# A change to a kernel

A Trainium2 kernel in raw Bass. Each change is traced through the code before it is run; then its result is given, and at the end why.

## The inputs

From the reference program:

~~~python
kernel_name = 'mk_prb_d2_jaxref_r4_36f51a'
~~~

The reference program's inputs, by name, type and shape:

~~~text
L0_attn_x: float32 [1, 2048, 512]
L0_attn_wq: float32 [512, 512]
L0_attn_wk: float32 [512, 128]
L0_attn_wv: float32 [512, 128]
L0_attn_wo: float32 [512, 512]
L0_ffn_W_up: float32 [2048, 512]
L0_ffn_W_gate: float32 [2048, 512]
L0_ffn_W_down: float32 [512, 2048]
L1_attn_Wq: float32 [512, 512]
L1_attn_bq: float32 [512]
L1_attn_Wk: float32 [512, 512]
L1_attn_bk: float32 [512]
L1_attn_Wv: float32 [512, 512]
L1_attn_bv: float32 [512]
L1_attn_Wg: float32 [512, 512]
L1_attn_bg: float32 [512]
L1_ffn_Wa: float32 [512, 1536]
L1_ffn_Wp: float32 [512, 512]
L1_ffn_w_std: float32 [16]
L1_ffn_w_rec: float32 [16]
~~~

## The kernel

This version passes the check below. Parts that the changes do not touch are left out, as marked.

~~~python
from contextlib import ExitStack
import numpy as np
import concourse.bass as bass
from concourse import mybir
F32 = mybir.dt.float32
F32R = mybir.dt.float32r
BF16 = mybir.dt.bfloat16
ALU = mybir.AluOpType
ACT = mybir.ActivationFunctionType
AX = mybir.AxisListType
P = 128
TOK = 2048
DIM = 512
KT = DIM // P
EXPERT = 2048
QT = TOK // P
CH = 512
NCH = TOK // CH
TPC = CH // P
# ... lines 20 to 26 left out
def chunk(c):
    return slice(c * CH, (c + 1) * CH)
# ... lines 29 to 75 left out
def product(pe, out, wh, wl, xh, xl):
    for k in range(KT):
        pe.matmul(out, wh(k), xh(k), start=k == 0, stop=False)
        pe.matmul(out, wh(k), xl(k), start=False, stop=False)
        mm = pe.matmul(out, wl(k), xh(k), start=False, stop=k == KT - 1)
    return mm
# ... lines 82 to 86 left out
def project0(nc, keep, A, X, xh, xl, ones_mean, eps, D):
    with ExitStack() as ctx:
        def sb(n, shape, dt=F32):
            return ctx.enter_context(nc.sbuf_tensor(f"p0_{n}", shape, dt))
        def psum(n, shape):
            return ctx.enter_context(nc.psum_tensor(f"p0_{n}", shape, F32))
        def sem(n):
            return keep.enter_context(nc.semaphore(f"p0_{n}"))
        COLS = QK0 + P
        PIECE = 1024
        NO = 3
# ... lines 98 to 100 left out
        wh, wl = sb("wh", [P, KT, COLS], F32R), sb("wl", [P, KT, COLS], F32R)
# ... lines 102 to 107 left out
        v_sb = [sb(f"v{i}", [P, 8, TPC, 32]) for i in range(2)]
# ... lines 109 to 113 left out
        S = {n: sem(n) for n in LN_SEMS}
        S["x_in"] = [sem(f"x_in{c}") for c in range(NCH)]
        w_in = [sem(f"w_in{k}") for k in range(KT)]
        w_high, w_low = sem("w_high"), sem("w_low")
# ... lines 118 to 123 left out
        low_done = sem("low_done")
        out_done = [sem(f"out_done{i}") for i in range(NO)]
        v_ones = sem("v_ones")
        v_done = sem("v_done")
        v_staged = sem("v_staged")
        v_out = [sem(f"v_out{i}") for i in range(2)]
# ... lines 130 to 132 left out
        tiles = [(c, j) for c in range(NCH) for j in range(5)]
# ... lines 134 to 147 left out
        def _(sp):
            def load_rope(c):
                sp.dma_start(rope[c % 2][:, :, :], D["rope"][:, :, chunk(c)]).then_inc(rope_in[c % 2], 16)
            for c in range(NCH):
                sp.dma_start(X[:, :, chunk(c)], D["x"].rearrange("(k p) n -> p k n", p=P)[:, :, chunk(c)])\
                    .then_inc(S["x_in"][c], 16)
                for k in ([2 * c, 2 * c + 1] if c < 2 else []):
                    if k >= 2:
                        sp.wait_ge(w_low, k - 1)
                    sp.dma_start(w_raw[k % 2][:, :], D["w0"][k * P:(k + 1) * P, :]).then_inc(w_in[k], 16)
                if c == 0:
                    sp.dma_start(sign[:, :], D["sign"]).then_inc(sign_in, 16)
                if c < 2:
                    load_rope(c)
            for n, (c, j) in enumerate(tiles):
                b = n % NO
                sp.wait_ge(low_done, n + 1)
# ... lines 165 to 173 left out
                if j == 4:
                    if c + 2 < NCH:
                        load_rope(c + 2)
                    sp.wait_ge(v_staged, c + 1)
                    sp.dma_start(D["v0"].rearrange("j p f -> p j f")[:, :, c * TPC * 32:(c + 1) * TPC * 32],
                                 v_sb[c % 2][:, :, :, :].rearrange("p j t w -> p j (t w)")).then_inc(v_out[c % 2], 16)
            for b in range(NO):
                sp.wait_ge(out_done[b], count[b])
            for b in range(2):
                sp.wait_ge(v_out[b], 16 * NCH // 2)
        @block.gpsimd
        def _(pool):
            for b in range(2):
                last = pool.memset(v_sb[b][:, :, :, 16:32], 1.0)
            last.then_inc(v_ones, 1)
            for n in range(len(tiles)):
                pool.wait_ge(high_done, n + 1)
                pool.tensor_tensor(ol[n % NO][:, :], rot[n % 2][:, :], oh[n % NO][:, :].bitcast(F32),
                                   ALU.subtract).then_inc(low_done, 1)
        @block.tensor
        def _(pe):
            L = [layernorm_steps(c, X, xh, xl, xc, sq, std, rstd, mean, var, ones_mean, eps, S) for c in range(NCH)]
            def project_pair(c, p):
# ... lines 197 to 199 left out
                for i in range(2):
                    cols = slice((2 * p + i) * P, (2 * p + i + 1) * P)
# ... lines 202 to 206 left out
            pe.wait_ge(w_low, KT)
            for c in range(NCH):
                if c + 1 < NCH:
                    L[c + 1]["mean"](pe)
                pe.wait_ge(S["low"], c + 1)
# ... lines 212 to 216 left out
                if c > 0:
                    pe.wait_ge(v_staged, c)
                for t in range(TPC):
                    cols = slice(c * CH + t * P, c * CH + (t + 1) * P)
# ... lines 221 to 224 left out
        def _(act):
# ... lines 226 to 235 left out
            def high(n):
# ... lines 237 to 239 left out
                act.activation(oh[n % NO][:, :], rot[n % 2][:, :], ACT.Copy).then_inc(high_done, 1)
# ... lines 241 to 243 left out
            for k in range(KT):
                act.wait_ge(w_in[k], 16)
                act.activation(wh[:, k, :], w_raw[k % 2][:, :], ACT.Copy).then_inc(w_high, 1)
# ... lines 247 to 270 left out
            assert n_abs == n_pieces
        @block.vector
        def _(dve):
            L = [layernorm_steps(c, X, xh, xl, xc, sq, std, rstd, mean, var, ones_mean, eps, S) for c in range(NCH)]
            def rotate(c, p):
# ... lines 276 to 284 left out
                if p < 2:
# ... lines 286 to 288 left out
                    outs = ((0, ALU.subtract), (2, ALU.add))
# ... lines 290 to 294 left out
                for i, (q, op) in enumerate(outs):
                    m = 5 * c + 2 * p + i
                    if m >= 2:
                        dve.wait_ge(low_done, m - 1)
                    dve.tensor_tensor(rot[m % 2][:, :], prod[:, q, :], prod[:, q + 1, :], op).then_inc(rotated, 1)
            L[0]["centre"](dve)
            for k in range(KT):
                dve.wait_ge(w_high, k + 1)
                dve.tensor_tensor(wl[:, k, :], w_raw[k % 2][:, :], wh[:, k, :].bitcast(F32), ALU.subtract)\
                    .then_inc(w_low, 1)
                if k == 0:
                    L[0]["scale"](dve)
                if k == 2:
                    L[0]["low"](dve)
            dve.wait_ge(sign_in, 16)
            dve.wait_ge(v_ones, 1)
            for c in range(NCH):
# ... lines 312 to 318 left out
                if more:
                    L[c + 1]["low"](dve)
                rotate(c, 2)
                dve.wait_ge(v_done, c + 1)
                if c >= 2:
                    dve.wait_ge(v_out[c % 2], 16)
                dve.tensor_copy(v_sb[c % 2][:, :, :, 0:16],
                                ps_v[:, :, :].rearrange("p t (j d) -> p j t d", j=8)).then_inc(v_staged, 1)
# ... lines 327 to 333 stand in the diff
FLIP_EARLY = EARLY_STEP + 3
FLIP_LATE = 2
LATE_CHUNK_STEP = PASS2_STEPS.index((NCH - 1, 0))
def attention(nc, keep, sems, name, cfg, q_d, k_d, v_d, o_d, m_d, neg_ident, band, block_ident, block_band):
    HG, KH, VH, DH, VW, SCALE = (cfg[k] for k in ("HG", "KH", "VH", "DH", "VW", "SCALE"))
# ... lines 339 to 352 stand in the diff
        def psum(n, shape):
            return ctx.enter_context(nc.psum_tensor(f"{name}_{n}", shape, F32))
        def sem(n):
            return reused(nc, keep, sems, f"attn_{n}")
        q_st = [sb(f"q{i}", [P, HG, TOK], F32R) for i in range(3)]
        k_st = [sb(f"k{i}", [P, KH, TOK], F32R) for i in range(3)]
        v_st = [sb(f"v{i}", [P, VH, QT, VW]) for i in range(3)]
        ex = [sb(f"ex{i}", [P, 2, CH]) for i in range(NE)]
        o_sb = [sb(f"o{i}", [P, CH]) for i in range(2)]
        junk = [sb(f"junk{i}", [P, CH]) for i in range(NB)]
        mx_part = sb("mx_part", [P, HG, QT, NCH])
        mx_early = sb("mx_early", [P, HG, EARLY_TILES])
        mx_late = sb("mx_late", [P, HG, TPC])
        rows = {True: [sb(f"rows_early{i}", [HG * EARLY_TILES, P], F32R) for i in range(2)],
                False: [sb(f"rows_late{i}", [HG * TPC, P], F32R) for i in range(2)]}
        ps_s = [psum(f"ps_s{i}", [P, 2, CH]) for i in range(2)]
        ps_o = psum("ps_o", [P, CH])
        ps_1 = [psum(f"ps_1{i}", [P, CH]) for i in range(NB)]
        cleared = sem("cleared")
        blank = sem("blank")
        part_init = sem("part_init")
        landed = [sem(f"landed{i}") for i in range(3)]
        scores1 = sem("scores1")
# ... lines 376 to 387 left out
        def first_col(c, t):
            return max(0, t - TPC * c) * P
        def bank1(entry, first=False):
            if entry >= NB or first:
                return entry % NB if not first else (entry + ENTRIES) % NB, entry - NB
            return entry, max(e for e in range(ENTRIES) if e % NB == entry) - ENTRIES
        def over_slots(eng, slot):
            turns = (GROUPS - 2) // 3
            with eng.Fori(0, turns) as turn:
                for s in range(3):
                    slot(turn, s)
            for s in range(2):
# ... lines 400 to 417 stand in the diff
                sp.wait_ge(taken1, use + 1)
                sp.sem_inc(sp_passed, 1)
                if not isinstance(use, int):
                    sp.wait_ge(rows_in[n], g * 16 + DMA0)
                    sp.sem_inc(sp_passed, 1)
                for part in range(2):
# ... lines 424 to 426 left out
                sp.dma_start(q_st[set_][96:98, :, cols].bitcast(F32),
                             m_d[n].rearrange("s (h i) q -> s h (i q)", h=HG)).then_inc(rows_in[n], 16)
            def store(g, c):
                b = c % 2
                sp.wait_ge(staged, g * NCH + (c + 1 + STAGED0))
                sp.sem_inc(sp_passed, 1)
                sp.dma_start(o_d[g, :, c * CH:(c + 1) * CH], o_sb[b][:, :]).then_inc(stored[b], 16)
# ... lines 434 to 441 stand in the diff
                g, set_ = turn * 3 + s, s % 3
                if loads:
                    sp.wait_ge(pv_done, g * STEPS + PV0)
                    sp.sem_inc(sp_passed, 1)
                    load(turn, s + 2, (s + 2) % 3)
                put_rows(g, set_, False, g * ENTRIES + (FIRST + (0 if last else FLIP_LATE * HG)))
                for c in range(NCH - 1):
                    store(g, c)
                if not last:
                    put_rows(g + 1, (s + 1) % 3, True, g * ENTRIES + (FIRST + (FLIP_EARLY + 1) * HG + 1))
                store(g, NCH - 1)
            over_slots(sp, slot)
            for b in range(2):
                sp.wait_ge(stored[b], 16 * NCH // 2 * GROUPS + DMA0)
# ... lines 456 to 463 stand in the diff
        @block.scalar
        def _(act):
            act.sem_inc(exp_done, EXP0)
            def slot(turn, s, last=False, loads=True):
                g = turn * 3 + s
                unit = 0
                for n, (c, t) in enumerate(PASS2_STEPS):
                    off = first_col(c, t)
                    for pair in range(PAIRS):
                        act.wait_ge(scores2, g * UNITS + unit + 1)
                        if pair == 0:
                            act.wait_ge(pv_done, g * STEPS + n + 1 - NE // PAIRS + PV0)
                        act.activation(ex[unit % NE][:, :, off:CH], ps_s[unit % 2][:, :, off:CH], ACT.Exp,
                                       scale=SCALE).then_inc(exp_done, 1)
                        unit += 1
            over_slots(act, slot)
# ... lines 480 to 486 stand in the diff
                    pe.wait_ge(taken1, base + (before + 1))
                pe.matmul(ps_1[bank][:, 0:w], q_st[set_][0:96, h, i * P:(i + 1) * P],
                          k_st[set_][0:96, h % KH, kc * CH:kc * CH + w], start=True, stop=True)\
                    .then_inc(scores1, 1)
            def flip(base, entry, count, early, first=False):
# ... lines 492 to 494 left out
                bank, before = bank1(entry, first)
                pe.wait_ge(taken1, base + (before + 1))
                pe.matmul(ps_1[bank][0:k, 0:P], m[:, :, :].rearrange("p h i -> p (h i)"),
                          neg_ident[:, :], start=True, stop=True).then_inc(scores1, 1)
            def times_v(g, set_, n, par):
# ... lines 500 to 502 left out
                if t == 0:
                    pe.wait_ge(staged, g * NCH + (c + STAGED0))
                for h in range(HG):
                    mm = pe.matmul(ps_o[h * CT:h * CT + VW, off:CH], v_st[set_][:, h % VH, t, :],
                                   ex[(n * PAIRS + h // 2) % NE][:, h % 2, off:CH],
# ... lines 508 to 516 stand in the diff
                base, entry = g * ENTRIES + FIRST, 0
# ... lines 518 to 524 stand in the diff
                        pe.wait_ge(rows_in[1], g * 16 + (16 + DMA0))
                    off = first_col(c, t)
                    for pair in range(PAIRS):
                        unit = n * PAIRS + pair
                        pe.wait_ge(exp_done, g * UNITS + (unit - 1) + EXP0)
                        for h in range(2):
                            mm = pe.matmul(ps_s[unit % 2][:, h, off:CH], k_st[set_][:, (2 * pair + h) % KH, t * P:(t + 1) * P],
                                           q_st[set_][:, 2 * pair + h, c * CH + off:(c + 1) * CH],
                                           start=True, stop=t < TPC * c)
                            if t >= TPC * c:
                                mm = pe.matmul(ps_s[unit % 2][:, h, off:off + P], block_ident[:, :], block_band[:, :],
                                               start=False, stop=True)
                        mm.then_inc(scores2, 1)
# ... lines 538 to 550 stand in the diff
                        entry += 1
                times_v(g, set_, STEPS - 1, NCH - 1)
            over_slots(pe, slot)
# ... lines 554 to 567 stand in the diff
                                                 scalar=NEG, op0=ALU.add, op1=ALU.max, accum_out=out)\
                            .then_inc(taken1, 1)
                    else:
                        dve.tensor_reduce(out, bank, AX.X, ALU.max).then_inc(taken1, 1)
            def whole_max(base, entry, early):
                tiles = slice(0, EARLY_TILES) if early else slice(EARLY_TILES, QT)
                dve.wait_ge(taken1, base + entry)
                dve.tensor_reduce((mx_early if early else mx_late)[:, :, :], mx_part[:, :, tiles, :], AX.X, ALU.max)\
                    .then_inc(part_max, 1)
            def take_rows(base, entry, g, early, first=False):
                n = 0 if early else 1
                high, low = rows[early]
                bank = ps_1[bank1(entry, first)[0]][0:high.shape[0], 0:P]
                dve.wait_ge(scores1, base + (entry + 1))
                if not isinstance(g, int) or g > 0 or not early:
                    dve.wait_ge(rows_out[n], g * 32 + DMA0)
                dve.tensor_copy(high[:, :], bank).then_inc(row_high, 1)
                dve.wait_ge(row_high, g * 2 + (n + 1))
                dve.tensor_tensor(low[:, :], bank, high[:, :].bitcast(F32), ALU.subtract).then_inc(taken1, 1)
            def stage(g, c):
# ... lines 588 to 595 stand in the diff
            take_rows(FIRST, -1, 0, True, True)
            def slot(turn, s, last=False, loads=True):
                g = turn * 3 + s
                base, entry = g * ENTRIES + FIRST, 0
                for n, (c, t) in enumerate(PASS2_STEPS):
                    if n == FLIP_LATE:
# ... lines 602 to 608 stand in the diff
                        if n == STEPS - 1:
                            whole_max(base, entry, False)
                    if n == FLIP_EARLY and not last:
                        take_rows(base, entry, g + 1, True)
                        entry += 1
                    if n > 0 and t == 0:
# ... lines 615 to 617 left out
def ternary_mlp(nc, keep, A, X, xh, xl, ones, D):
    with ExitStack() as ctx:
        def sb(n, shape, dt=F32):
            return ctx.enter_context(nc.sbuf_tensor(f"mlp_{n}", shape, dt))
        def psum(n, shape):
            return ctx.enter_context(nc.psum_tensor(f"mlp_{n}", shape, F32))
        def sem(n):
            return keep.enter_context(nc.semaphore(f"mlp_{n}"))
# ... lines 626 to 649 left out
        low_done = sem("low_done")
# ... lines 651 to 657 left out
        def _(sp):
            views = [D["wup"].rearrange("(k p) e -> p k e", p=P), D["wgate"].rearrange("(k p) e -> p k e", p=P)]
            def load(q, done):
                for i in range(3):
                    sp.wait_ge(quantised, done + i)
                    sp.sem_inc(passed_sp, 1)
                    src = views[i][:, :, bass.ds(q * CH, CH)] if i < 2 else \
                        D["wdown"][bass.ds(q * CH, CH), :].rearrange("(e p) d -> p e d", p=P)
                    sp.dma_start(raw[i][:, :, :], src).then_inc(raw_in[i], 16)
# ... lines 667 to 673 left out
        def _(pe):
# ... lines 675 to 677 left out
            def up_gate(q, b, c, e):
                n = c * ET + e
                cols = slice(e * P, (e + 1) * P)
# ... lines 681 to 687 left out
            def down(q, b, c, e):
                n = c * ET + e
                pe.wait_ge(low_done, q * STEPS_Q + (n + 1 + LEAD))
                if e == 0:
                    pe.wait_ge(y_taken, q * NCH + (c + LEAD))
                for m in range(KT):
                    cols = slice(m * P, (m + 1) * P)
# ... lines 695 to 708 left out
        def _(act):
            act.sem_inc(silu_done, LEAD)
            act.wait_ge(scale, 4)
            with act.Fori(0, QUARTERS // 2) as it:
                for b in range(2):
                    q = it * 2 + b
                    for n in range(STEPS_Q):
# ... lines 716 to 722 left out
                        act.activation(hh[n % 2][:, :], hid[n % 2][:, :], ACT.Copy).then_inc(high_done, 1)
        @block.vector
        def _(dve):
# ... lines 726 to 744 left out
            def add_chunk(q, c):
                dve.wait_ge(down_done, q * STEPS_Q + ((c + 1) * ET + LEAD))
                for m in range(KT):
                    last = dve.scalar_tensor_tensor(out=X[:, m, chunk(c)], in0=ps_y[:, m, :], scalar=out_scale[:, 0:1],
                                                    in1=X[:, m, chunk(c)], op0=ALU.mult, op1=ALU.add)
                last.then_inc(y_taken, 1)
            for i in range(3):
                quantise(0, i, 16, i)
            with dve.Fori(0, QUARTERS // 2) as it:
                for b in range(2):
                    q = it * 2 + b
                    for n in range(STEPS_Q):
# ... lines 757 to 760 left out
                        dve.wait_ge(low_done, q * STEPS_Q + (n + LEAD))
# ... lines 762 to 764 left out
                        dve.tensor_tensor(hl[n % 2][:, :], hid[n % 2][:, :], hh[n % 2][:, :].bitcast(F32),
                                          ALU.subtract).then_inc(low_done, 1)
# ... lines 767 to 790 left out
def project_out(nc, keep, sems, name, heads, rows, X, o_d, z_d, w_d, y_d):
    with ExitStack() as ctx:
        def sb(n, shape, dt=F32):
            return ctx.enter_context(nc.sbuf_tensor(f"{name}_{n}", shape, dt))
# ... lines 795 to 798 left out
        wh, wl = sb("wh", [P, KT, DIM], F32R), sb("wl", [P, KT, DIM], F32R)
# ... lines 800 to 804 left out
        w_in, w_high, w_low = sem("w_in"), sem("w_high"), sem("w_low")
        o_in = [sem(f"o_in{c}") for c in range(NCH)]
        normed, high_done, low_done = sem("normed"), sem("high_done"), sem("low_done")
# ... lines 808 to 855 left out
        def _(pe):
            pe.wait_ge(w_low, 1)
            for c in range(NCH):
                pe.wait_ge(low_done, c + 1)
                if c >= 2:
                    pe.wait_ge(added, c - 1)
                for m in range(KT):
                    cols = slice(m * P, (m + 1) * P)
# ... lines 864 to 866 left out
def gated_cumsum(nc, keep, X, xh, xl, ones_mean, eps, D):
    with ExitStack() as ctx:
        def sb(n, shape, dt=F32):
            return ctx.enter_context(nc.sbuf_tensor(f"gc_{n}", shape, dt))
        def psum(n, shape):
            return ctx.enter_context(nc.psum_tensor(f"gc_{n}", shape, F32))
        def sem(n):
            return keep.enter_context(nc.semaphore(f"gc_{n}"))
        MAPS = 4
        NB = 6
# ... lines 877 to 879 left out
        wh, wl = sb("wh", [P, MAPS, KT, DIM], F32R), sb("wl", [P, MAPS, KT, DIM], F32R)
# ... lines 881 to 890 left out
        bank = [psum(f"bank{i}", [P, CH]) for i in range(NB)]
        S = {n: sem(n) for n in LN_SEMS}
        S["x_in"] = None
        w_in, w_high, w_low = sem("w_in"), sem("w_high"), sem("w_low")
        bias_in = sem("bias_in")
        ready = sem("ready")
        mapped = sem("mapped")
# ... lines 898 to 904 left out
        def _(sp):
            sp.dma_start(bias[:, :, :], D["bias"]).then_inc(bias_in, 16)
            for n in range(MAPS * KT):
                if n > 0:
                    sp.wait_ge(w_low, n)
                i, k = n // KT, n % KT
                sp.dma_start(w_raw[:, :], D["wl1"][i, k * P:(k + 1) * P, :]).then_inc(w_in, 16)
        @block.tensor
        def _(pe):
# ... lines 914 to 920 left out
            for n, (c, m) in enumerate(units):
                if m == 0:
                    if c + 1 < NCH:
                        L[c + 1]["mean"](pe)
                    pe.wait_ge(S["low"], c + 1)
                cols = slice(m * P, (m + 1) * P)
                for j in range(MAPS):
                    freed(n * MAPS + j)
                    if n == 0:
                        pe.wait_ge(w_low, (j + 1) * KT)
                    product(pe, bank[(n * MAPS + j) % NB][:, :], lambda k: wh[:, j, k, cols],
                            lambda k: wl[:, j, k, cols], lambda k: xh[:, k, chunk(c)],
                            lambda k: xl[:, k, chunk(c)]).then_inc(mapped, 1)
# ... lines 934 to 936 left out
        def _(act):
            L = [layernorm_steps(c, X, xh, xl, xc, sq, std, rstd, mean, var, ones_mean, eps, S) for c in range(NCH)]
            for n in range(MAPS * KT):
# ... lines 940 to 945 left out
                act.wait_ge(w_in, 16 * (n + 1))
                act.activation(wh[:, n // KT, n % KT, :], w_raw[:, :], ACT.Copy).then_inc(w_high, 1)
            act.wait_ge(bias_in, 16)
            for n, (c, m) in enumerate(units):
# ... lines 950 to 952 left out
                act.wait_ge(mapped, MAPS * n + 1)
# ... lines 954 to 957 left out
                act.wait_ge(mapped, MAPS * n + 4)
# ... lines 959 to 966 left out
        def _(dve):
# ... lines 968 to 970 left out
            for n in range(MAPS * KT):
# ... lines 972 to 977 left out
                dve.wait_ge(w_high, n + 1)
                dve.tensor_tensor(wl[:, n // KT, n % KT, :], w_raw[:, :], wh[:, n // KT, n % KT, :].bitcast(F32),
                                  ALU.subtract).then_inc(w_low, 1)
            dve.wait_ge(ready, 2)
            dve.wait_ge(bias_in, 16)
            for n, (c, m) in enumerate(units):
# ... lines 984 to 989 left out
                dve.wait_ge(mapped, MAPS * n + 2)
# ... lines 991 to 1002 left out
                dve.scalar_tensor_tensor(out=qg[:, :], in0=bank[(n * MAPS + 2) % NB][:, :], scalar=bias[:, 2, m:m + 1],
                                         in1=gate[:, :], op0=ALU.add, op1=ALU.mult).then_inc(qg_done, 1)
                if m == 3 and more:
                    L[c + 1]["low"](dve)
        @block.gpsimd
        def _(pool):
            for n, (c, m) in enumerate(units):
# ... lines 1010 to 1015 left out
                pool.tensor_tensor(X[:, m, chunk(c)], X[:, m, chunk(c)], z[:, :], ALU.add).then_inc(added, 1)
def project1(nc, keep, used, xh, xl, D):
    with ExitStack() as ctx:
        def sb(n, shape, dt=F32):
            return ctx.enter_context(nc.sbuf_tensor(f"p1_{n}", shape, dt))
        def psum(n, shape):
            return ctx.enter_context(nc.psum_tensor(f"p1_{n}", shape, F32))
        def sem(n):
            return keep.enter_context(nc.semaphore(f"p1_{n}"))
        H, DH, TAIL = 16, 32, 8
        NO, NB = 3, 4
        w = [sb(f"w{i}", [P, KT, DIM]) for i in range(3)]
        wh = [sb(f"wh{i}", [P, KT, DIM], F32R) for i in range(3)]
        wl = [sb(f"wl{i}", [P, KT, DIM], F32R) for i in range(3)]
        gains = sb("gains", [P, 2, H])
        clipped, roots = sb("clipped", [P, 2, H]), sb("roots", [P, 2, H])
        col = sb("col", [P, H, DH])
        swap, stay = sb("swap", [P, H]), sb("stay", [P, H])
        tmp = [sb(f"tmp{i}", [P, KT, H, TAIL]) for i in range(4)]
        oh = [sb(f"oh{i}", [P, CH], F32R) for i in range(NO)]
        ol = [sb(f"ol{i}", [P, CH], F32R) for i in range(NO)]
        v_sb = [sb(f"v{i}", [P, H, 2 * DH]) for i in range(2)]
        bank = [psum(f"bank{i}", [P, CH]) for i in range(NB)]
        v_bank = [psum(f"v_bank{i}", [P, DIM]) for i in range(2)]
        w_in = [sem(f"w_in{i}") for i in range(3)]
# ... lines 1041 to 1044 left out
        tails = sem("tails")
        w_high, w_low = sem("w_high"), sem("w_low")
        mapped = sem("mapped")
        high_done, low_done = sem("high_done"), sem("low_done")
        out_done = [sem(f"out_done{i}") for i in range(NO)]
        v_ones = sem("v_ones")
        v_mapped, v_staged = sem("v_mapped"), sem("v_staged")
        v_out = [sem(f"v_out{i}") for i in range(2)]
        block = ctx.enter_context(nc.Block())
        tiles = [(i, m, c) for i in range(2) for m in range(KT) for c in range(NCH)]
        @block.sync
        def _(sp):
            for s in used.values():
                sp.sem_clear(s)
            sp.dma_start(gains[:, :, :], D["gains"].unsqueeze(0).to_broadcast([P, 2, H])).then_inc(gains_in, 16)
            for i in range(3):
                sp.dma_start(w[i][:, :, :], D["wa"].rearrange("(k p) n -> p k n", p=P)[:, :, i * DIM:(i + 1) * DIM])\
                    .then_inc(w_in[i], 16)
            for n, (i, m, c) in enumerate(tiles):
                b = n % NO
                sp.wait_ge(low_done, n + 1)
                for s, t in enumerate((oh[b], ol[b])):
                    sp.dma_start((D["q1"], D["k1"])[i][4 * m:4 * m + 4, s, :, chunk(c)], t[:, :].bitcast(F32))\
                        .then_inc(out_done[b], 16)
            vd = D["v1"].rearrange("g p (h t w) -> p g h t w", h=2, t=QT)
            for t in range(QT):
                sp.wait_ge(v_staged, t + 1)
                for h in range(2):
                    sp.dma_start(vd[:, :, h, t, :], v_sb[t % 2][:, h:H:2, :]).then_inc(v_out[t % 2], 16)
            for b in range(NO):
                sp.wait_ge(out_done[b], 32 * sum(n % NO == b for n in range(len(tiles))))
            for b in range(2):
                sp.wait_ge(v_out[b], 32 * QT // 2)
        @block.gpsimd
        def _(pool):
            for b in range(2):
                last = pool.memset(v_sb[b][:, :, DH:2 * DH], 1.0)
            last.then_inc(v_ones, 1)
        @block.scalar
        def _(act):
            act.wait_ge(prep, 1)
            act.activation(roots[:, :, :], clipped[:, :, :], ACT.Sqrt).then_inc(rooted, 1)
            for i in range(3):
                act.wait_ge(*((tails, 6) if i < 2 else (w_in[2], 16)))
                act.activation(wh[i][:, :, :], w[i][:, :, :], ACT.Copy).then_inc(w_high, 1)
            for n in range(len(tiles)):
                act.wait_ge(mapped, n + 1)
                if n >= NO:
                    act.wait_ge(out_done[n % NO], 32 * (n // NO))
                act.activation(oh[n % NO][:, :], bank[n % NB][:, :], ACT.Copy).then_inc(high_done, 1)
        @block.vector
        def _(dve):
            dve.wait_ge(gains_in, 16)
            dve.tensor_scalar(clipped[:, :, :], gains[:, :, :], 1e-8, None, ALU.max).then_inc(prep, 1)
            dve.tensor_scalar(swap[:, :], gains[:, 1, :], THRESHOLD, None, ALU.is_gt).then_inc(prep, 1)
            dve.wait_ge(prep, 2)
            dve.tensor_scalar(stay[:, :], swap[:, :], -1.0, 1.0, ALU.mult, ALU.add).then_inc(prep, 1)
            dve.wait_ge(rooted, 1)
            dve.tensor_copy(col[:, :, 0:DH - TAIL], roots[:, 0, :].unsqueeze(2).to_broadcast([P, H, DH - TAIL]))\
                .then_inc(prep, 1)
            dve.tensor_copy(col[:, :, DH - TAIL:DH], roots[:, 1, :].unsqueeze(2).to_broadcast([P, H, TAIL]))\
                .then_inc(prep, 1)
            dve.wait_ge(prep, 5)
            for i in range(2):
                dve.wait_ge(w_in[i], 16)
                dve.tensor_tensor(w[i][:, :, :], w[i][:, :, :], col[:, :, :].rearrange("p h d -> p (h d)").unsqueeze(1)
                                  .to_broadcast([P, KT, DIM]), ALU.mult).then_inc(scaled, 1)
            dve.wait_ge(scaled, 2)
            tail = [w[i][:, :, :].rearrange("p k (h d) -> p k h d", h=H)[:, :, :, DH - TAIL:DH] for i in range(2)]
            for j, (i, mask) in enumerate(((0, stay), (1, swap), (1, stay), (0, swap))):
                dve.tensor_tensor(tmp[j][:, :, :, :], tail[i], mask[:, :].unsqueeze(1).unsqueeze(3)
                                  .to_broadcast([P, KT, H, TAIL]), ALU.mult).then_inc(tails, 1)
            dve.wait_ge(tails, 4)
            for i in range(2):
                dve.tensor_tensor(tail[i], tmp[2 * i][:, :, :, :], tmp[2 * i + 1][:, :, :, :], ALU.add)\
                    .then_inc(tails, 1)
            for i in range(3):
                dve.wait_ge(w_high, i + 1)
                dve.tensor_tensor(wl[i][:, :, :], w[i][:, :, :], wh[i][:, :, :].bitcast(F32), ALU.subtract)\
                    .then_inc(w_low, 1)
            for n in range(len(tiles)):
                dve.wait_ge(high_done, n + 1)
                dve.tensor_tensor(ol[n % NO][:, :], bank[n % NB][:, :], oh[n % NO][:, :].bitcast(F32),
                                  ALU.subtract).then_inc(low_done, 1)
            dve.wait_ge(v_ones, 1)
            for t in range(QT):
                dve.wait_ge(v_mapped, t + 1)
                if t >= 2:
                    dve.wait_ge(v_out[t % 2], 32 * (t // 2))
                dve.tensor_copy(v_sb[t % 2][:, :, 0:DH], v_bank[t % 2][:, :].rearrange("p (h d) -> p h d", h=H))\
                    .then_inc(v_staged, 1)
        @block.tensor
        def _(pe):
            for n, (i, m, c) in enumerate(tiles):
                if n % (KT * NCH) == 0:
                    pe.wait_ge(w_low, i + 1)
                if n >= NB:
                    pe.wait_ge(low_done, n - NB + 1)
                cols = slice(m * P, (m + 1) * P)
                product(pe, bank[n % NB][:, :], lambda k: wh[i][:, k, cols], lambda k: wl[i][:, k, cols],
                        lambda k: xh[:, k, chunk(c)], lambda k: xl[:, k, chunk(c)]).then_inc(mapped, 1)
            pe.wait_ge(w_low, 3)
            for t in range(QT):
                if t >= 2:
                    pe.wait_ge(v_staged, t - 1)
                cols = slice(t * P, (t + 1) * P)
                product(pe, v_bank[t % 2][:, :], lambda k: xh[:, k, cols], lambda k: xl[:, k, cols],
                        lambda k: wh[2][:, k, :], lambda k: wl[2][:, k, :]).then_inc(v_mapped, 1)
def build(nc, D):
    def scratch(name, shape):
        D[name] = nc.dram_tensor(name, shape, F32, kind="Internal").ap()
    for n, cfg in enumerate((ATTN0, ATTN1)):
        G, HG = cfg["GROUPS"], cfg["HG"]
        scratch(f"q{n}", (G * HG, 2, cfg["DH"], TOK))
        scratch(f"k{n}", (G * cfg["KH"], 2, cfg["DH"], TOK))
        scratch(f"v{n}", (G, P, cfg["VH"] * QT * cfg["VW"]))
        scratch(f"o{n}", (G, P, TOK))
        scratch(f"z{n}", (G * HG, TOK))
        scratch(f"m{n}_early", (2, HG * EARLY_TILES, P))
        scratch(f"m{n}_late", (2, HG * TPC, P))
    with ExitStack() as keep, ExitStack() as ctx:
        def sb(n, shape, dt=F32):
            return ctx.enter_context(nc.sbuf_tensor(n, shape, dt))
        X = sb("X", [P, KT, TOK])
# ... lines 1169 to 1173 left out
        filled, shaped, shaped2, shaped3, shaped4 = (
            keep.enter_context(nc.semaphore(n)) for n in ("filled", "shaped", "shaped2", "shaped3", "shaped4"))
        sems = {}
        with nc.Block() as block:
# ... lines 1178 to 1183 left out
            def _(pool):
# ... lines 1185 to 1189 left out
                pool.affine_select(out=neg_ident[:, :], in_=neg_ident[:, :], compare_op=ALU.not_equal, fill=-1.0,
                                   base=0, pattern=[[1, P]], channel_multiplier=-1).then_inc(shaped, 1)
                pool.affine_select(out=band[:, CH - P:CH], in_=band[:, CH - P:CH], compare_op=ALU.is_ge, fill=NEG,
                                   base=0, pattern=[[-1, P]], channel_multiplier=1).then_inc(shaped2, 1)
                pool.affine_select(out=block_ident[:, :], in_=block_ident[:, :], compare_op=ALU.not_equal, fill=1.0,
                                   base=0, pattern=[[1, P]], channel_multiplier=-1).then_inc(shaped3, 1)
                pool.affine_select(out=block_band[:, :], in_=block_band[:, :], compare_op=ALU.is_ge, fill=-1e30,
                                   base=0, pattern=[[1, P]], channel_multiplier=-1).then_inc(shaped4, 1)
        with ExitStack() as inner:
            xh = inner.enter_context(nc.sbuf_tensor("xh0", [P, KT, TOK], F32R))
            xl = inner.enter_context(nc.sbuf_tensor("xl0", [P, KT, TOK], F32R))
            project0(nc, keep, A, X, xh, xl, ones_mean, eps, D)
            ternary_mlp(nc, keep, A, X, xh, xl, ones, D)
        attention(nc, keep, sems, "a0", ATTN0, D["q0"], D["k0"], D["v0"], D["o0"], (D["m0_early"], D["m0_late"]), neg_ident, band, block_ident, block_band)
        reciprocals(nc, keep, sems, "r0", 32, 32, D["o0"], D["z0"])
        project_out(nc, keep, sems, "w0", 32, 32, X, D["o0"], D["z0"], D["wo"], None)
        with ExitStack() as inner:
            xh = inner.enter_context(nc.sbuf_tensor("xh1", [P, KT, TOK], F32R))
            xl = inner.enter_context(nc.sbuf_tensor("xl1", [P, KT, TOK], F32R))
            gated_cumsum(nc, keep, X, xh, xl, ones_mean, eps, D)
            project1(nc, keep, sems, xh, xl, D)
        attention(nc, keep, sems, "a1", ATTN1, D["q1"], D["k1"], D["v1"], D["o1"], (D["m1_early"], D["m1_late"]), neg_ident, band, block_ident, block_band)
        reciprocals(nc, keep, sems, "r1", 16, 64, D["o1"], D["z1"])
        project_out(nc, keep, sems, "w1", 16, 64, X, D["o1"], D["z1"], D["wp"], D["out"])
# ... lines 1214 to 1218 left out
def kernel(**inputs):
# ... lines 1220 to 1229 left out
    std, low = head * 24 + np.arange(24)[None, :], head * 8 + np.arange(8)[None, :]
    cols = np.concatenate([np.concatenate([std, 1280 + low], 1).reshape(-1),
# ... lines 1232 to 1250 left out
    D = {n[3:]: nc.dram_tensor(n, v.shape, mybir.dt.from_np(v.dtype), kind="ExternalInput").ap()
         for n, v in arrays.items()}
    D["out"] = nc.dram_tensor("out_0", (DIM, TOK), F32, kind="ExternalOutput").ap()
# ... lines 1254 to 1256 left out
~~~

## The check

Each version is built for the chip and then run in the instruction-level simulator with its race detector on. The run must end, and the outputs must be finite and agree with the reference within bounds. A version can fail by a data race, a semaphore race, a deadlock, NaN or inf, wrong values, a read of memory that it has not written, or a refusal by the build. The simulator fills memory that was never written with NaN and refuses most reads of bytes that still belong to an earlier tile. The race detector takes semaphore waits and drains, with what follows from them, as order. Queue order serves between TensorE's matmuls and transposes, except in the row-tile case below; on another engine it does not order a compute instruction's write after an earlier compute instruction's read, whatever the distance. It also counts as data races, when nothing orders them, two engines on one PSUM bank and 32-partition quadrant, reads included; two matmuls from different row tiles of one tiling mode into one bank and quadrant; and two Pool instructions in which different Q7 cores both read or both write the same 16 partitions, the cores being counted from each operand's start partition. A wait on an engine's compute instruction covers its earlier compute instructions. Most reads of SBUF or PSUM bytes last written under another tensor's name are refused, padding included.

## Change 1, to the kernel above

~~~diff
--- before.py
+++ after.py
@@ -327,7 +327,6 @@
             dve.wait_ge(summed, n_pieces)
             dve.tensor_reduce(A["abs_sums"][:, :], parts[:, :, :], AX.X, ALU.add).then_inc(sums_done, 1)
 PASS2_STEPS = [(c, t) for c in range(NCH) for t in range(TPC * (c + 1))]
-PASS1_STEPS = [(i, kc) for i in range(QT) for kc in range(i // TPC + 1)]
 STEPS = len(PASS2_STEPS)
 EARLY_TILES = QT - TPC
 EARLY_STEP = sum(i // TPC + 1 for i in range(EARLY_TILES)) - 1
@@ -339,14 +338,17 @@
     GROUPS = cfg["GROUPS"]
     PAIRS = HG // 2
     KC = 3 * DH
+    CLEAR0 = 96 if KC == 96 else 0
     CT = P // HG
     UNITS = STEPS * PAIRS
+    USES1 = [(i, h, kc) for i in range(QT) for h in range(HG) for kc in range(i // TPC + 1)]
+    assert len(USES1) == STEPS * HG
     ENTRIES = STEPS * HG + 2
     FIRST = STEPS * HG + 1
     NB = 3
     NE = 4
     EXP0, PV0, STAGED0, DMA0 = 2, 4, 1, 16
-    LOADS = 5 * 16
+    LOADS = 6 * 16
     with ExitStack() as ctx:
         def sb(n, shape, dt=F32):
             return ctx.enter_context(nc.sbuf_tensor(f"{name}_{n}", shape, dt))
@@ -400,18 +402,21 @@
                 slot(turns, s, last=s == 1, loads=False)
         @block.sync
         def _(sp):
-            def load(turn, s, set_):
+            def load(turn, s, set_, clearing=None):
                 g = turn * 3 + s
+                if clearing is not None and CLEAR0 < KC:
+                    sp.wait_ge(blank, clearing)
                 sp.dma_start(k_st[set_][0:2 * DH].bitcast(F32), k_d[bass.ds(g * KH, KH)].rearrange("h s r n -> (s r) h n"))\
                     .then_inc(landed[set_], 16)
+                for r in (0, DH):
+                    sp.dma_start(q_st[set_][r:r + DH].bitcast(F32), q_d[bass.ds(g * HG, HG), 0]
+                                 .rearrange("h r n -> r h n")).then_inc(landed[set_], 16)
+                sp.dma_start(v_st[set_][:, :, :, :].rearrange("p h t w -> p (h t w)"),
+                             v_d[g]).then_inc(landed[set_], 16)
                 sp.dma_start(k_st[set_][2 * DH:KC].bitcast(F32), k_d[bass.ds(g * KH, KH), 0].rearrange("h r n -> r h n"))\
                     .then_inc(landed[set_], 16)
-                sp.dma_start(q_st[set_][0:DH].bitcast(F32), q_d[bass.ds(g * HG, HG), 0].rearrange("h r n -> r h n"))\
-                    .then_inc(landed[set_], 16)
-                sp.dma_start(q_st[set_][DH:KC].bitcast(F32), q_d[bass.ds(g * HG, HG)].rearrange("h s r n -> (s r) h n"))\
-                    .then_inc(landed[set_], 16)
-                sp.dma_start(v_st[set_][:, :, :, :].rearrange("p h t w -> p (h t w)"),
-                             v_d[g]).then_inc(landed[set_], 16)
+                sp.dma_start(q_st[set_][2 * DH:KC].bitcast(F32), q_d[bass.ds(g * HG, HG), 1]
+                             .rearrange("h r n -> r h n")).then_inc(landed[set_], 16)
             def put_rows(g, set_, early, use):
                 n = 0 if early else 1
                 cols = slice(0, EARLY_TILES * P) if early else slice(EARLY_TILES * P, TOK)
@@ -434,8 +439,7 @@
             for counter in (*rows_in, *rows_out, *stored):
                 sp.sem_inc(counter, DMA0)
             for s in range(2):
-                sp.wait_ge(blank, s + 1)
-                load(0, s, s)
+                load(0, s, s, s + 1)
             put_rows(0, 0, True, STEPS * HG)
             sp.wait_ge(blank, 3)
             def slot(turn, s, last=False, loads=True):
@@ -456,8 +460,9 @@
         @block.gpsimd
         def _(pool):
             for s in range(3):
-                for st in (q_st[s], k_st[s]):
-                    pool.memset(st[(96 if KC == 96 else 0):P].bitcast(F32), 0.0).then_inc(cleared, 1)
+                if s > 0:
+                    pool.memset(q_st[s][CLEAR0:P].bitcast(F32), 0.0).then_inc(cleared, 1)
+                pool.memset(k_st[s][CLEAR0:P].bitcast(F32), 0.0).then_inc(cleared, 1)
                 pool.wait_ge(cleared, 2 * (s + 1))
                 pool.memset(k_st[s][96:98].bitcast(F32), 1.0).then_inc(blank, 1)
                 pool.wait_ge(blank, s + 1)
@@ -480,7 +485,8 @@
         @block.tensor
         def _(pe):
             pe.sem_inc(pv_done, PV0)
-            def max_scores(base, entry, set_, i, kc, h, first=False):
+            def max_scores(base, entry, set_, use, first=False):
+                i, h, kc = use
                 w = min(CH, (i + 1) * P - kc * CH)
                 bank, before = bank1(entry, first)
                 if not first or base + before >= 0:
@@ -508,9 +514,8 @@
                                    start=t == 0, stop=t == TPC * c + TPC - 1)
                 mm.then_inc(pv_done, 1)
             pe.wait_ge(landed[0], LOADS)
-            for n, (i, kc) in enumerate(PASS1_STEPS):
-                for h in range(HG):
-                    max_scores(FIRST, n * HG + h - FIRST, 0, i, kc, h, True)
+            for n, use in enumerate(USES1):
+                max_scores(FIRST, n - FIRST, 0, use, True)
             flip(FIRST, -1, 1, True, True)
             def slot(turn, s, last=False, loads=True):
                 g, set_, nxt = turn * 3 + s, s, (s + 1) % 3
@@ -518,7 +523,7 @@
                 if not last:
                     pe.wait_ge(landed[nxt], (turn + (s + 1) // 3) * LOADS + LOADS)
                 for n, (c, t) in enumerate(PASS2_STEPS):
-                    heads1 = [] if last else list(range(HG))
+                    uses1 = [] if last else USES1[n * HG:(n + 1) * HG]
                     if n == 0:
                         pe.wait_ge(rows_in[0], g * 16 + (16 + DMA0))
                     if n == LATE_CHUNK_STEP:
@@ -538,13 +543,13 @@
                         if pair == 0 and n == FLIP_LATE:
                             flip(base, entry, g * 2 + 2, False)
                             entry += 1
-                        if heads1:
-                            max_scores(base, entry, nxt, *PASS1_STEPS[n], heads1.pop(0))
+                        if uses1:
+                            max_scores(base, entry, nxt, uses1.pop(0))
                             entry += 1
                     if n > 0:
                         times_v(g, set_, n - 1, c)
-                    for h in heads1:
-                        max_scores(base, entry, nxt, *PASS1_STEPS[n], h)
+                    for use in uses1:
+                        max_scores(base, entry, nxt, use)
                         entry += 1
                     if n == FLIP_EARLY and not last:
                         flip(base, entry, g * 2 + 3, True)
@@ -554,14 +559,15 @@
         @block.vector
         def _(dve):
             dve.sem_inc(staged, STAGED0)
+            dve.memset(q_st[0][CLEAR0:P].bitcast(F32), 0.0).then_inc(cleared, 1)
             dve.memset(mx_part[:, :, :, :], NEG).then_inc(part_init, 1)
             dve.wait_ge(part_init, 1)
-            def maxima(base, entry, i, kc, first=False):
-                w = min(CH, (i + 1) * P - kc * CH)
-                for h in range(HG):
-                    dve.wait_ge(scores1, base + (entry + h + 1))
+            def maxima(base, entry, n, first=False):
+                for j, (i, h, kc) in enumerate(USES1[n * HG:(n + 1) * HG]):
+                    w = min(CH, (i + 1) * P - kc * CH)
+                    dve.wait_ge(scores1, base + (entry + j + 1))
                     dve.sem_inc(dve_passed, 1)
-                    b = bank1(entry + h, first)[0]
+                    b = bank1(entry + j, first)[0]
                     bank, out = ps_1[b][:, 0:w], mx_part[:, h, i, kc:kc + 1]
                     if kc == i // TPC:
                         dve.tensor_tensor_reduce(out=junk[b][:, 0:w], in0=bank, in1=band[:, CH - w:CH], scale=1.0,
@@ -588,8 +594,8 @@
                 dve.wait_ge(pv_done, g * STEPS + sum(cc <= c for cc, _ in PASS2_STEPS) + PV0)
                 dve.wait_ge(stored[c % 2], g * (16 * NCH // 2) + (16 * (c // 2) + DMA0))
                 dve.tensor_copy(o_sb[c % 2][:, :], ps_o[:, :]).then_inc(staged, 1)
-            for n, (i, kc) in enumerate(PASS1_STEPS):
-                maxima(FIRST, n * HG - FIRST, i, kc, True)
+            for n in range(STEPS):
+                maxima(FIRST, n * HG - FIRST, n, True)
                 if n == EARLY_STEP:
                     whole_max(FIRST, (n + 1) * HG - FIRST, True)
             whole_max(FIRST, -1, False)
@@ -602,7 +608,7 @@
                         take_rows(base, entry, g, False)
                         entry += 1
                     if not last:
-                        maxima(base, entry, *PASS1_STEPS[n])
+                        maxima(base, entry, n)
                         entry += HG
                         if n == EARLY_STEP:
                             whole_max(base, entry, True)
~~~

### Trace

1. Hunks in diff order.
- `PASS1_STEPS` goes; `USES1` replaces it in order (i, h, kc), with `CLEAR0` added and `LOADS` raised from 80 to 96.
- `load` gets a `clearing` argument, a conditional wait on `blank`, and six DMAs in a new order. It touches `k_st`, `q_st`, `v_st` and `landed`.
- The initial calls become `load(0, s, s, s + 1)`; their unconditional `sp.wait_ge(blank, s + 1)` goes.
- Pool no longer clears `q_st[0]`; it still clears `k_st[0]` and sets 1 and 2.
- PE `max_scores` takes a `use`; the first pass and `uses1` follow the new order.
- DVE gains the memset of `q_st[0][CLEAR0:P]` with an increment of `cleared`; `maxima` walks `USES1` in slices of HG.

2. Does the new order of pass 1 still agree with the maxima? STEPS is 4+8+12+16 = 40, and the number of (i, kc) pairs is also 40, so `USES1` has 40*HG items. Entry e on PE is `USES1[e]`: the first pass uses `n - FIRST`, the slots use `USES1[n * HG:(n + 1) * HG]`. DVE takes slice n at `entry + j`. Both sides compute `w` from the same i and kc, and `bank1` depends only on the entry. They agree at the first, middle and last trips.

3. Does the early maximum see all of its tiles? EARLY_TILES is 12 and EARLY_STEP is 4*1+4*2+4*3-1 = 23. After step 23, 24*HG uses are done, which is exactly every (i, h, kc) with i below 12. `whole_max` waits for `taken1` at `base + entry`, so all its `mx_part` columns are written. The rest finish at step 39. This closes. `junk[b]` is still tied to bank b, and scores for entry e follow the `taken1` of the bank's earlier entry, so its writes stay ordered.

4. Do the six loads fill the same rows? For k: rows 0:2DH carry (s r), then 2DH:KC carry s = 0, as before. For q: `for r in (0, DH)` writes the high part twice, and rows 2DH:KC get index 1. The removed pair wrote high into 0:DH, then high and low into DH:3DH. The result is identical. There is 1 + 2 + 1 + 1 + 1 = 6 DMAs of 16, which is 96 = `LOADS`. PE waits for full multiples of 96, in line with the Trainium skill's DMA page, where only the full count says that the data landed. For set 0 the second-turn value is 192, after two loads. This closes.

5. Counts of `cleared`. Set 0: Pool adds one (k), DVE adds one (q), and Pool waits for 2. Sets 1 and 2: Pool adds two each and waits for 4 and 6. At the first wait Pool has issued only one increment, so the value 2 needs DVE's. No alternative increment can meet it. DVE's memset is its first data instruction and depends on nothing of Pool, so there is no cycle. It is a VectorE write of zeros into SBUF through the fp32 bitcast, start partition 0 or 96, which is legal. Pool's 1.0 write comes after its own clear through `cleared`.

6. Which attentions take the new wait? In `project1`, DH is 32, and the store of a 128-row tile to `q1[4*m:4*m+4, s, :, chunk]` requires 32 rows per head. ATTN1 has KC = 96, CLEAR0 = 96, and `CLEAR0 < KC` is false. ATTN0's values are 16 wide (`v_sb[..., 0:16]`), and the conditional in `CLEAR0` itself serves a KC other than 96. With CLEAR0 = 0 its loads wait for `blank` 1 and 2. `blank` 1 follows `cleared` 2, which covers DVE's memset, so ATTN0's DMA into rows 0:KC is ordered.

7. For ATTN1, do the unguarded loads overlap a clear? They write rows 0:96, and the memsets write 96:128. The byte ranges are disjoint, so the loads themselves are safe. Pass 1 reads `q_st[set_][0:96]` and `k_st[set_][0:96]`, disjoint too.

8. Is the row DMA into `q_st[0][96:98]` ordered after the clear? `put_rows(0, 0, True, STEPS * HG)` begins with `sp.wait_ge(taken1, use + 1)`. That value comes from DVE's `take_rows`, after DVE's memset of `q_st[0]`; a wait on an engine's compute instruction covers its earlier compute instructions. So q of set 0 is ordered even without `blank`. This is why that clear moved to DVE.

9. What then orders `k_st[0][96:128]` in ATTN1? Pool writes it twice: zeros, then `pool.memset(k_st[s][96:98].bitcast(F32), 1.0).then_inc(blank, 1)`. The first full-height reader is pass 2, step 0:
`pe.matmul(ps_s[unit % 2][:, h, off:CH], k_st[set_][:, (2 * pair + h) % KH, t * P:(t + 1) * P], ...`
with all 128 partitions. PE's printed waits before that read, for g = 0:
- `landed[0]` at 96: load(0,0), now without a wait on `blank`.
- `landed[1]` at 96: load(0,1), likewise unguarded.
- `rows_in[0]` at 16 + 16 = 32: DMA0 from `sp.sem_inc`, plus 16 from the DMA at the end of `put_rows(0, 0, True, ...)`.
- `exp_done` at 0 - 1 + 2 = 1: ACT's opening `sem_inc`.
- `taken1`: DVE, which waited for `scores1` from PE.

10. Can `rows_in[0]` carry `blank`? SP's order is the two loads, then `put_rows(0, 0, True, STEPS * HG)`, and only afterwards `sp.wait_ge(blank, 3)`. The row DMA is issued before that wait, so its completion says nothing about Pool. Before the change, the wait for `blank` 1 stood in front of load(0,0), so `landed[0]` carried it to PE; the condition dropped exactly that link.

11. Is there another path from Pool? The printed waits on `cleared` are Pool's own. The ones on `blank` are Pool's own, the conditional one in `load`, and SP's wait for 3. DVE's new memset waits on nothing of Pool. `rows_in[1]`, whose DMA comes after SP's wait for 3, is awaited by PE only at `LATE_CHUNK_STEP`, index 4+8+12 = 24; steps 0 to 23 read `k_st[0]` earlier. Lines 424-426, 492-494 and 500-502 are left out; they sit inside `put_rows`, `flip` and `times_v`, and nothing printed suggests a Pool wait there. The path is missing.

12. Would time hide it? Pool's two short memsets run at the start, and PE reaches pass 2 after 40*HG score matmuls. The values would very likely be right. Between two engines the detector accepts only semaphore waits and drains, with what follows from them, as order, however, and the Trainium skill states in its architecture overview that engines run in parallel and synchronize only through semaphores. Distance in time does not order the write and the read.

13. Other sets: `k_st[1]` and `k_st[2]` are first read at full height in slots 1 and 2, after `rows_in[0]` from a `put_rows` that follows SP's wait for `blank` 3. Those are ordered, also for `q_st[1]` and `q_st[2]`. Only set 0's k in the second attention is open.

14. Weighing: the reordering, load counts, clears and ATTN0 close. The one fault is Pool's write of `k_st[0][96:128]` in ATTN1 against PE's pass 2 reads, unordered on every schedule as printed. The forecast is a data race in SBUF, with finite and probably correct numbers behind it.

Verdict before the run: it fails with a data race (chance of passing: 9 in 100).

### Result

The version failed with a data race.

~~~text
RaceCondition: Single-core race (core 0)
READ(a1_k0) without proper synchronization with prior op WRITE(a1_k0) which is Pool instruction #79, but this READ is only synchronized with Pool instructions through #78.
Prior Instruction I-17645 :  PL Memset out=[dt.float32@a1_k0_set+393216:[[4096, 32], [1, 4096]]] mode=Const constant=0  update:S[attn_cleared]++1
Current Instruction I-18707 :  PE Matmult wait:S[attn_exp_done]>=R[PE_tmp_18704] out=[dt.float32@a1_ps_s0_set:[[1024, 128], [1, 512]]] in=[dt.float32r@a1_q0_set:[[4096, 128], [1, 512]], dt.float32r@a1_k0_set:[[4096, 128], [1, 128]]] start_tensor_calc=True stop_tensor_calc=False tile_size=(128, 128) tile_position=(0, 0) 
~~~

## Trying a fix

Step 10 found this: the WRITE, Pool's Memset I-17645 at offset 393216 = 96 * 4096, is `k_st[0][96:128]`, and the READ, I-18707, is a pass 2 matmul over 128 partitions. Waiting for `blank` 3 before the first `put_rows` lets `rows_in[0]` carry Pool's writes to PE.

~~~diff
--- before.py
+++ after.py
@@ -441,6 +441,6 @@
             for s in range(2):
                 load(0, s, s, s + 1)
+            sp.wait_ge(blank, 3)
             put_rows(0, 0, True, STEPS * HG)
-            sp.wait_ge(blank, 3)
             def slot(turn, s, last=False, loads=True):
                 g, set_ = turn * 3 + s, s % 3
~~~

Every pass 2 read of slot 0 follows `rows_in[0]` at 32, whose DMA SP now issues after all Pool clears and ones. Pool waits only on `cleared`, fed by itself and DVE's first memset, and on its own `blank`, so no cycle appears. No count or space changes. Later slots were already covered. The remaining risk is a second fault further into the second attention, since the first attention had already run. Chance of passing: 92 in 100.

The patched version passed the check.

The run confirms that this wait, now in front of the first `put_rows`, closes the reported race, and the check found no second fault; the patched version was not run on a chip. It cures the fault and keeps the unguarded loads. It gives up letting the first row DMA go out before Pool has cleared sets 1 and 2. A PE wait for `blank` 1 before slot 0's pass 2 is another place, untested.

## Why change 1 failed

The deciding rule is on the Trainium skill's architecture page: engines run in parallel and synchronize only through semaphores. Before the change `sp.wait_ge(blank, s + 1)` stood before `load(0, s, s)`, so PE's wait on `landed[0]` carried Pool's writes. The order that the change dropped is therefore missing on a chip too. Pool's memsets of set 0 stand at the start of its stream, and PE goes through all of pass 1 before the read, so actual harm there is unclear; not run.

The trace in hindsight. The forecast before the first run was right, and by the real cause. Steps 9 to 11 decided it, and the patched version, which changes only the link named in step 10, bears them out. Step 2's "Entry e on PE is `USES1[e]`" is too strict for the slots: `flip` takes an entry there at step `FLIP_LATE`, before that step's uses, and another at the end of step `FLIP_EARLY`, so later uses sit one or two entries higher, on PE and DVE alike. The message confirms KC = 96 in a1 and the missing path, which step 11 rested partly on left-out lines inside `put_rows`, `flip` and `times_v`. Step 6 inferred that ATTN0 has another KC; its configuration is not printed, and the report names only `a1`, which fits. Step 12's "very likely" correct values stay not run. Step 9 noted that Pool writes those rows twice; the message names the zero memset only. The 1.0 memset of rows 96:98 was likely unordered in the same way, and the wait for `blank` 3 covers both.

To carry over. When a wait is made conditional because its own DMA no longer overlaps a clear, list every later read or write that took its order from that DMA's semaphore, and check that another wait still carries the clear to it for each configuration.
